# A change to a kernel

A Trainium2 kernel in Tile for eight cores. Each change is traced through the code before it is run; then its result is given, and at the end why.

## The inputs

From the reference program:

~~~python
kernel_name = 'mk_seq_preln_d1_jaxref_r4_00af31'
~~~

The reference program's inputs, by name, type and shape, before any split over the cores:

~~~text
L0_attn_x: bfloat16 [4, 2048, 256]
L0_attn_Wq: bfloat16 [256, 256]
L0_attn_bq: bfloat16 [256]
L0_attn_Wk: bfloat16 [256, 256]
L0_attn_bk: bfloat16 [256]
L0_attn_Wv: bfloat16 [256, 256]
L0_attn_bv: bfloat16 [256]
L0_attn_Wo: bfloat16 [256, 256]
L0_attn_bo: bfloat16 [256]
L0_ffn_W_r: bfloat16 [256, 256]
L0_ffn_W_k: bfloat16 [256, 256]
L0_ffn_W_v: bfloat16 [256, 256]
L0_ffn_mu_r: bfloat16 [256]
L0_ffn_mu_k: bfloat16 [256]
~~~

## The kernel

This version passes the check below.

~~~python
import contextlib
import numpy as np
import concourse.bass as bass
from concourse import mybir
from concourse.masks import make_identity
F32 = mybir.dt.float32
BF16 = mybir.dt.bfloat16
ACT = mybir.ActivationFunctionType
ALU = mybir.AluOpType
AX = mybir.AxisListType
E = 256
H = 16
N = 2048
NQ = 128
NT = 8
NB = 16
HORDER = (0, 2, 4, 6, 1, 3, 5, 7, 8, 10, 12, 14, 9, 11, 13, 15)
STAND_IN = 52.0
def input_shard_spec():
    return {"L0_attn_x": (("core_a", "core_b"), None, None)}
def kernel(tc, ins, outs):
    nc = tc.nc
    x = ins["L0_attn_x"]
    out = outs[0]
    pid = nc.sync.partition_id()
    half = nc.sync.snap(pid % 2)
    own = nc.sync.snap((pid % 2) * 1024)
    pe_half = nc.tensor.snap((nc.tensor.partition_id() % 2) * 128)
    halo = nc.sync.snap(2047 - (pid % 2) * 1024)
    with contextlib.ExitStack() as st:
        cst = st.enter_context(tc.tile_pool(name="cst", bufs=1))
        wk = st.enter_context(tc.tile_pool(name="wk", bufs=2))
        pools = {}
        def psum(name, bufs=1):
            cm = tc.psum_pool(name=name, bufs=bufs, reuse_waits="tile")
            pools[name] = (cm, cm.__enter__())
        def psum_close(name):
            pools.pop(name)[0].__exit__(None, None, None)
        def pt(name, dt, shape=None, tag=None):
            shape = shape or [128, 512 if dt == F32 else 1024]
            return pools[name][1].tile(shape, dt, name=tag or name, tag=tag or name)
        nc.scalar.preload_act_table(ACT.Exp)
        x_sb = cst.tile([128, NB, E], BF16, name="x_sb")
        xq = cst.tile([128, NT, E], BF16, name="xq")
        wnat = {}
        for w in ("L0_attn_Wk", "L0_attn_Wq", "L0_attn_Wv", "L0_attn_Wo", "L0_ffn_W_r", "L0_ffn_W_k", "L0_ffn_W_v"):
            wnat[w] = cst.tile([128, 2, E], BF16, name="n_" + w)
        def load_w(eng, w):
            eng.dma_start(out=wnat[w][:], in_=ins[w][:, :].rearrange("(o p) f -> p o f", p=128))
        xv = x[0, :, :].rearrange("(h b p) f -> p b h f", h=2, p=128)
        def load_x(b0):
            nc.sync.dma_start(out=x_sb[:, b0:b0 + 2, :], in_=xv[:, b0 // 2, :, :])
        def load_xh(b0, nb, h):
            nc.sync.dma_start(out=x_sb[:, b0:b0 + nb, :].rearrange("p (b h) f -> p b h f", h=2)[:, :, h, :],
                              in_=xv[:, b0 // 2:(b0 + nb) // 2, h, :])
        ident = cst.tile([128, 128], BF16, name="ident")
        make_identity(nc, ident[:])
        zt = cst.tile([128, 512], BF16, name="zt")
        nc.vector.memset(zt[:], 0.0)
        load_x(0)
        load_x(2)
        load_w(nc.scalar, "L0_attn_Wk")
        load_w(nc.scalar, "L0_attn_Wq")
        cols = cst.tile([128, 3, 2], BF16, name="cols")
        def load_col(k, vn):
            nc.gpsimd.dma_start(out=cols[:, k, :], in_=ins[vn][:].rearrange("(c p) -> p c", p=128),
                                allow_slow_non_contiguous=True)
        mhalf = cst.tile([128, 4], F32, name="mhalf")
        nc.gpsimd.memset(mhalf[:], -0.5)
        v_aug = cst.tile([128, NB, H, 17], BF16, name="v_aug")
        nc.gpsimd.memset(v_aug[:, :, :, 16:17], 1.0)
        load_col(0, "L0_attn_bq")
        chan = np.arange(128)
        par = (chan // 16) % 2
        hm = np.zeros((128, 8), np.float32)
        hm[chan, chan // 16] = 1.0
        ptab = nc.inline_tensor(np.concatenate([np.stack([1 - par, par], 1), hm], 1).astype(np.float32),
                                name="ptab")
        pm = cst.tile([128, 10], F32, name="pm")
        hmask = pm[:, 2:10]
        load_x(4)
        load_x(6)
        nc.sync.dma_start(out=pm[:], in_=ptab[:, :])
        load_w(nc.scalar, "L0_attn_Wv")
        bv_bc = cst.tile([128, E], BF16, name="bv_bc")
        bo_bc = cst.tile([128, E], BF16, name="bo_bc")
        nc.sync.dma_start(out=bv_bc[:], in_=ins["L0_attn_bv"][:].partition_broadcast(128))
        load_xh(8, 8, 0)
        load_xh(8, 8, 1)
        nc.sync.dma_start(out=xq[:], in_=x[0, bass.ds(own, 1024), :].rearrange("(b p) f -> p b f", p=128))
        hx = cst.tile([1, E], BF16, name="hx")
        nc.sync.dma_start(out=hx[:], in_=x[0, bass.ds(halo, 1), :])
        for w in ("L0_attn_Wo", "L0_ffn_W_r", "L0_ffn_W_k", "L0_ffn_W_v"):
            load_w(nc.sync, w)
        nc.sync.dma_start(out=bo_bc[:], in_=ins["L0_attn_bo"][:].partition_broadcast(128))
        table = nc.inline_tensor(np.array([[0.0], [1.0]], np.float32), name="half_table")
        halff = cst.tile([1, 1], F32, name="halff")
        nc.sync.dma_start(out=halff[:], in_=table[bass.ds(half, 1), :])
        wq = cst.tile([128, 2, 2, 2, 128], BF16, name="wq")
        nc.vector.memset(wq[:], 0.0)
        ones = cst.tile([128, 1], BF16, name="ones")
        rec_all = cst.tile([128, NT, H], F32, name="rec_all")
        rec_h = cst.tile([H, 1], F32, name="rec_h")
        yT = cst.tile([128, 2, NT * NQ + 1], BF16, name="yT")
        NP = 8
        pbuf = [cst.tile([128, 3 * 512], BF16, name=f"pbuf{i}") for i in range(NP)]
        bias_q = cst.tile([128, 2, 2], F32, name="bias_q")
        mu = cst.tile([128, 2, 2], F32, name="mu")
        mu1 = cst.tile([128, 2, 2], F32, name="mu1")
        xb = cst.tile([128, NT, E], F32, name="xb")
        wkT = cst.tile([128, 2, E], BF16, name="wkT")
        wvT = cst.tile([128, 2, E], BF16, name="wvT")
        woT = cst.tile([128, 2, E], BF16, name="woT")
        wrA = cst.tile([128, 2, E], BF16, name="wrA")
        wrB = cst.tile([128, 2, E], BF16, name="wrB")
        wkA = cst.tile([128, 2, E], BF16, name="wkA")
        wkB = cst.tile([128, 2, E], BF16, name="wkB")
        wv2 = cst.tile([128, 2, E], BF16, name="wv2")
        def wt_psum(w, bank):
            for ih in range(2):
                for oh in range(2):
                    nc.tensor.transpose(bank[:, ih * 256 + oh * 128: ih * 256 + oh * 128 + 128],
                                        wnat[w][:, oh, ih * 128:(ih + 1) * 128], ident[:])
            return bank[:, 0:512].rearrange("p (i o) -> p i o", i=2)
        def mbank(dt):
            return pt("m", dt)
        def warm(dst, k):
            for _ in range(k):
                nc.tensor.matmul(dst, lhsT=zt[:, 0:128], rhs=zt[:, 0:dst.shape[-1]], start=True, stop=True)
        def bn(src, npart=128, cnt=[0]):
            cnt[0] += 1
            bs = wk.tile([128, 6], F32, name="bs", tag="bs", bufs=8)
            nc.vector.bn_stats(out=bs[:npart], in_=src)
            return bs
        def rstd(var, n, npart, rs):
            ve = wk.tile([128, 4], F32, name="ve", tag="ve", bufs=4)
            nc.vector.tensor_scalar(out=ve[:npart, :n], in0=var, scalar1=1e-5, scalar2=None, op0=ALU.add)
            nc.gpsimd.tensor_tensor(out=rs, in0=ve[:npart, :n], in1=mhalf[:npart, :n], op=ALU.pow)
        def ln_apply(dst, src, mean, rs):
            nc.vector.tensor_scalar(out=dst, in0=src, scalar1=mean, scalar2=rs, op0=ALU.subtract, op1=ALU.mult)
        kT = cst.tile([128, 2, N], BF16, name="kT")
        qT = cst.tile([128, 2, 2, NT * NQ], BF16, name="qT")
        xnT = cst.tile([128, 2, N], BF16, name="xnT")
        xn_all = cst.tile([128, NB, E], BF16, name="xn_all")
        mv_all = cst.tile([128, NB, 2], F32, name="mv_all")
        rs_all = cst.tile([128, NB], F32, name="rs_all")
        nmr = cst.tile([128, NB], F32, name="nmr")
        bst = {}
        def stats(b):
            bst[b] = bn(x_sb[:, b, :])
        def aggr(b):
            nc.vector.bn_aggr(out=mv_all[:, b, :], in_=bst[b][:])
        def blk_rstd(b0, n):
            rstd(mv_all[:, b0:b0 + n, 1], n, 128, rs_all[:, b0:b0 + n])
        def v_apply(b):
            ln_apply(xn_all[:, b, :], x_sb[:, b, :], mv_all[:, b, 0:1], rs_all[:, b:b + 1])
        def blk_nmr(b0, n):
            sl = slice(b0, b0 + n)
            nc.vector.scalar_tensor_tensor(out=nmr[:, sl], in0=mv_all[:, sl, 0], scalar=-1.0, in1=rs_all[:, sl],
                                           op0=ALU.mult, op1=ALU.mult)
        def p_apply(b):
            nc.gpsimd.tensor_scalar(out=xn_all[:, b, :], in0=x_sb[:, b, :], scalar1=rs_all[:, b:b + 1],
                                    scalar2=nmr[:, b:b + 1], op0=ALU.mult, op1=ALU.add)
        def blk_tr(b0, n, bank, eng="dve"):
            for b in range(n):
                for i in range(2):
                    nc.tensor.transpose(bank[:, i * n * 128 + b * 128: i * n * 128 + b * 128 + 128],
                                        xn_all[:, b0 + b, i * 128:(i + 1) * 128], ident[:])
            dst = xnT[:, :, b0 * 128:(b0 + n) * 128]
            src = bank[:, 0:2 * n * 128].rearrange("p (i c) -> p i c", i=2)
            if eng == "act":
                nc.scalar.copy(dst, src)
            else:
                nc.vector.tensor_copy(dst, src)
        def half_k(G, b0, n, bank, eng="dve"):
            nc_ = n * 128
            for i in range(2):
                nc.tensor.matmul(bank[:, 0:nc_], lhsT=wkT[:, i, G * 128:(G + 1) * 128],
                                 rhs=xnT[:, i, b0 * 128:b0 * 128 + nc_], start=(i == 0), stop=(i == 1))
            dst = kT[:, G, b0 * 128:b0 * 128 + nc_]
            if eng == "act":
                nc.scalar.copy(dst, bank[:, 0:nc_])
            elif eng == "both":
                nc.scalar.copy(dst[:, 0:nc_ // 2], bank[:, 0:nc_ // 2])
                nc.vector.tensor_copy(dst[:, nc_ // 2:], bank[:, nc_ // 2:nc_])
            else:
                nc.vector.tensor_copy(dst, bank[:, 0:nc_])
        def quad_k(qd, G, bank):
            half_k(G, 4 * qd, 4, bank)
        def pair_v(kb, bank):
            for u in range(2):
                for i in range(2):
                    nc.tensor.matmul(bank[:, u * 256:(u + 1) * 256],
                                     lhsT=xnT[:, i, (kb + u) * 128:(kb + u + 1) * 128],
                                     rhs=wvT[:, i, :], start=(i == 0), stop=(i == 1))
            nc.vector.tensor_tensor(
                out=v_aug[:, kb:kb + 2, :, 0:16],
                in0=bank[:, 0:512].rearrange("p (u h d) -> p u h d", u=2, h=H),
                in1=bv_bc[:, :].rearrange("p (h d) -> p h d", h=H).unsqueeze(1).to_broadcast([128, 2, H, 16]),
                op=ALU.add)
        def q_mm(t, e, G, dst):
            for i in range(2):
                nc.tensor.matmul(dst, lhsT=wq[:, i, e, G, :], rhs=xnT[:, i, bass.ds(pe_half + 2 * t * NQ, NQ)],
                                 start=(i == 0), stop=(i == 1))
        def q_proj(t, e, bq):
            for G in range(2):
                q_mm(t, e, G, bq[:, G * NQ:(G + 1) * NQ])
            nc.vector.tensor_tensor(
                out=qT[:, e, :, t * NQ:(t + 1) * NQ], in0=bq[:, 0:2 * NQ].rearrange("p (g c) -> p g c", g=2),
                in1=bias_q[:, e, :].unsqueeze(2).to_broadcast([128, 2, NQ]), op=ALU.add)
        units = [(t, kq, h) for t in range(NT) for kq in range(4) for h in HORDER]
        chunks = [units[i:i + 3] for i in range(0, len(units), 3)]
        NC = len(chunks)
        acc = {}
        stile = {}
        def emit_s(n):
            ch = chunks[n]
            s = stile[n] = pt("s", F32, [128, 3, 512])
            for i in range(4):
                for u, (t, kq, h) in enumerate(ch):
                    G, j, e = h // 8, (h % 8) // 2, h % 2
                    kb = 4 * kq + i
                    nc.tensor.matmul(s[:, u, i * NQ:(i + 1) * NQ],
                                     lhsT=kT[32 * j:32 * j + 32, G, kb * 128:(kb + 1) * 128],
                                     rhs=qT[32 * j:32 * j + 32, e, G, t * NQ:(t + 1) * NQ],
                                     start=True, stop=True)
        def emit_exp(n):
            p_ = pbuf[n % NP]
            nu = len(chunks[n])
            nc.scalar.activation(out=p_[:, 0:nu * 512], in_=stile[n][:, 0:nu, :].rearrange("p u c -> p (u c)"),
                                 func=ACT.Exp, bias=-STAND_IN)
        def emit_pv(n):
            p_ = pbuf[n % NP]
            done = []
            for u, (t, kq, h) in enumerate(chunks[n]):
                first = kq == 0 and h == HORDER[0]
                last = kq == 3 and h == HORDER[-1]
                if first:
                    acc[t] = pt("a", F32)
                for i in range(4):
                    o = (u * 4 + i) * NQ
                    nc.tensor.matmul(acc[t][:, h * 17:(h + 1) * 17], lhsT=p_[:, o:o + 128],
                                     rhs=v_aug[:, 4 * kq + i, h, :], start=first and i == 0, stop=last and i == 3,
                                     skip_group_check=True)
                if last:
                    normalise(t)
                    done.append(t)
            return done
        hs_ = {}
        def warm_acc(k):
            a = acc[max(acc)]
            for _ in range(2 * k):
                nc.tensor.matmul(a[:, 272:512], lhsT=zt[:, 0:128], rhs=zt[:, 0:240], start=False, stop=False,
                                 skip_group_check=True)
        def normalise(t):
            a3 = acc[t][:, 0:H * 17].rearrange("p (h c) -> p h c", h=H)
            nc.vector.reciprocal(rec_all[:, t, :], a3[:, :, 16])
            hs = hs_[t] = wk.tile([128, E], BF16, name="hs", tag="hs")
            nc.vector.tensor_tensor(out=hs[:].rearrange("p (h d) -> p h d", h=H), in0=a3[:, :, 0:16],
                                    in1=rec_all[:, t, :].unsqueeze(2).to_broadcast([128, H, 16]), op=ALU.mult)
        def post(t):
            T = {}
            c0 = t * NQ + 1
            tail = t == NT - 1
            def bank(dt, tag):
                return pt("tl", dt, tag=tag) if tail else mbank(dt)
            def s1():
                bt = bank(BF16, "u0")
                hT = T["hT"] = wk.tile([128, 2, NQ], BF16, name="hT", tag="hT")
                for i in range(2):
                    nc.tensor.transpose(bt[:, i * 128:i * 128 + NQ], hs_[t][:, i * 128:(i + 1) * 128], ident[:])
                nc.vector.tensor_copy(hT[:], bt[:, 0:256].rearrange("p (i c) -> p i c", i=2))
            def s2():
                bo, hT = bank(F32, "u1"), T["hT"]
                for i in range(2):
                    nc.tensor.matmul(bo[:, 0:256], lhsT=hT[:, i, :], rhs=woT[:, i, :], start=(i == 0), stop=(i == 1))
                x1 = T["x1"] = wk.tile([128, E], F32, name="x1", tag="x1", bufs=3)
                nc.vector.tensor_tensor(out=x1[:], in0=bo[:, 0:256], in1=xb[:, t, :], op=ALU.add)
                bs = bn(x1[:])
                mv = T["mv"] = wk.tile([128, 2], F32, name="mv2", tag="mv2")
                rs = T["rs"] = wk.tile([128, 1], F32, name="rs2", tag="rs2")
                nc.vector.bn_aggr(out=mv[:], in_=bs[:])
                rstd(mv[:, 1:2], 1, 128, rs[:])
            def s3():
                y = T["y"] = wk.tile([128, E], BF16, name="y", tag="y")
                for i in range(2 if tail else 1):
                    sl = slice(128 * i, 128 * i + 128) if tail else slice(0, E)
                    ln_apply(y[:, sl], T["x1"][:, sl], T["mv"][:, 0:1], T["rs"][:, 0:1])
            def s4():
                y = T["y"]
                if tail:
                    for i in range(2):
                        bt = pt("tl", BF16, tag=("u2", "u3")[i])
                        nc.tensor.transpose(bt[:, 0:NQ], y[:, i * 128:(i + 1) * 128], ident[:])
                        (nc.vector.tensor_copy, nc.scalar.copy)[i](yT[:, i, c0:c0 + NQ], bt[:, 0:NQ])
                    return
                bt = mbank(BF16)
                for i in range(2):
                    nc.tensor.transpose(bt[:, i * 128:i * 128 + NQ], y[:, i * 128:(i + 1) * 128], ident[:])
                nc.vector.tensor_copy(yT[:, :, c0:c0 + NQ], bt[:, 0:256].rearrange("p (i c) -> p i c", i=2))
            def s5(o):
                bk = bank(F32, ("u4", "u5")[o])
                for q, (wA, sh) in enumerate(((wkB, 0), (wkA, 1))):
                    for i in range(2):
                        nc.tensor.matmul(bk[:, 0:NQ], lhsT=wA[:, i, o * 128:(o + 1) * 128],
                                         rhs=yT[:, i, c0 - 1 + sh:c0 - 1 + sh + NQ],
                                         start=(q == 0 and i == 0), stop=(q == 1 and i == 1))
                if o == 0:
                    T["ka"] = wk.tile([128, 2, NQ], BF16, name="ka", tag="ka")
                u_ = wk.tile([128, NQ], F32, name="u_", tag="u_")
                if tail and o == 1:
                    nc.scalar.activation(out=u_[:], in_=bk[:, 0:NQ], func=ACT.Relu)
                else:
                    nc.vector.tensor_scalar(out=u_[:], in0=bk[:, 0:NQ], scalar1=0.0, scalar2=None, op0=ALU.max)
                nc.vector.tensor_tensor(out=T["ka"][:, o, :], in0=u_[:], in1=u_[:], op=ALU.mult)
            def s6(q):
                if q == 0:
                    T["br"] = bank(F32, "u0")
                wA, sh = ((wrB, 0), (wrA, 1))[q]
                for i in range(2):
                    nc.tensor.matmul(T["br"][:, 0:256], lhsT=yT[:, i, c0 - 1 + sh:c0 - 1 + sh + NQ], rhs=wA[:, i, :],
                                     start=(q == 0 and i == 0), stop=(q == 1 and i == 1))
            def s7():
                th = T["th"] = wk.tile([128, E], F32, name="th", tag="th")
                nc.scalar.activation(out=th[:], in_=T["br"][:, 0:256], func=ACT.Tanh, scale=0.5)
            def s8():
                bv, ka = bank(F32, "u1"), T["ka"]
                for o in range(2):
                    nc.tensor.matmul(bv[:, 0:256], lhsT=ka[:, o, :], rhs=wv2[:, o, :], start=(o == 0), stop=(o == 1))
                mm = wk.tile([128, E], F32, name="mm", tag="mm")
                nc.vector.scalar_tensor_tensor(out=mm[:], in0=T["th"][:], scalar=1.0, in1=bv[:, 0:256],
                                               op0=ALU.add, op1=ALU.mult)
                ob = T["ob"] = cst.tile([128, E], BF16, name=f"ob{t}")
                nc.vector.tensor_tensor(out=ob[:], in0=mm[:], in1=T["x1"][:], op=ALU.add)
            def s9():
                ob = T["ob"]
                ev = cst.tile([128, 8, E], BF16, name=f"ev{t}")
                with tc.collective(replica_groups=[list(range(8))], shared_outs=[ev[:]], sems=1) as cc:
                    (recv,) = cc.sems
                    inc = cc.remote_dma_broadcast_einops(ev[:], ob[:], remote_sem=recv, repeat="R p f -> S p R f")
                    cc.wait_inc(recv, inc, acquire=[ev[:]])
                ov = out[:, :, :].rearrange("b n f -> (b n) f").rearrange("(r n) f -> n r f", r=8)
                nc.sync.dma_start(out=ov[t * NQ:(t + 1) * NQ], in_=ev[:])
            d = 7 if t == 0 else 0
            return [(1, s1), (2, s2), (4, s3), (5, s4), (8 + d, lambda: s5(0)), (9 + d, lambda: s5(1)), (10 + d, lambda: s6(0)),
                    (11 + d, lambda: s6(1)), (12 + d, s7), (13 + d, s8), (14 + d, s9)]
        X = {}
        def h_q():
            b = mbank(F32)
            for G in range(2):
                for e in range(2):
                    for i in range(2):
                        nc.tensor.matmul(b[:, G:G + 1], lhsT=wq[:, i, e, G, :], rhs=xnT[:, i, N - 1:N],
                                         start=(e == 0 and i == 0), stop=(e == 1 and i == 1))
            qh = wk.tile([128, 2], F32, name="qh", tag="qh", bufs=1)
            nc.vector.scalar_tensor_tensor(out=qh[:], in0=cols[:, 0, :], scalar=4.0, in1=b[:, 0:2], op0=ALU.mult, op1=ALU.add)
            X["qd"] = wk.tile([128, 2, 8], BF16, name="qd", tag="qd", bufs=1)
            for G in range(2):
                nc.vector.tensor_scalar(out=X["qd"][:, G, :], in0=hmask, scalar1=qh[:, G:G + 1],
                                        scalar2=None, op0=ALU.mult)
        def h_s(part):
            if part == 0:
                X["s"] = mbank(F32)
            b = X["s"]
            for kb in range(8 * part, 8 * part + 8):
                for G in range(2):
                    nc.tensor.matmul(b[:, kb * 16 + G * 8:kb * 16 + G * 8 + 8], lhsT=kT[:, G, kb * 128:(kb + 1) * 128],
                                     rhs=X["qd"][:, G, :], start=True, stop=True)
        def h_exp():
            X["p"] = wk.tile([128, NB, H], BF16, name="ph", tag="ph", bufs=1)
            nc.scalar.activation(out=X["p"][:].rearrange("p k h -> p (k h)"), in_=X["s"][:, 0:256], func=ACT.Exp,
                                 bias=-STAND_IN)
        def h_pv(part):
            if part == 0:
                X["o"] = mbank(F32)
            b = X["o"]
            for kb in range(4 * part, 4 * part + 4):
                nc.tensor.matmul(b[0:H, 0:272], lhsT=X["p"][:, kb, :], rhs=v_aug[:, kb, :, :].rearrange("p h c -> p (h c)"),
                                 start=(kb == 0), stop=(kb == NB - 1))
            if part < 3:
                return
            o3 = b[0:H, 0:272].rearrange("p (h c) -> p h c", h=H)
            dg = wk.tile([H, H], F32, name="dg", tag="dg", bufs=1)
            nc.vector.tensor_tensor(out=dg[:], in0=o3[:, :, 16], in1=ident[0:H, 0:H], op=ALU.mult)
            nc.vector.tensor_reduce(out=rec_h[:], in_=dg[:], axis=AX.X, op=ALU.add)
            nc.vector.reciprocal(rec_h[:], rec_h[:])
            X["h"] = wk.tile([H, H, 16], BF16, name="hh", tag="hh", bufs=1)
            nc.vector.scalar_tensor_tensor(out=X["h"][:], in0=o3[:, :, 0:16], scalar=rec_h[:, 0:1],
                                           in1=ident[0:H, 0:H].unsqueeze(2).to_broadcast([H, H, 16]), op0=ALU.mult, op1=ALU.mult)
        def h_c():
            b = mbank(F32)
            for i in range(2):
                nc.tensor.matmul(b[:, i:i + 1], lhsT=X["h"][:, 8 * i:8 * i + 8, :].rearrange("p h d -> p (h d)"),
                                 rhs=ones[0:H, 0:1], start=True, stop=True)
            X["hc"] = wk.tile([128, 2], BF16, name="hc", tag="hc", bufs=1)
            nc.vector.tensor_copy(X["hc"][:], b[:, 0:2])
        def h_o():
            b = mbank(F32)
            for i in range(2):
                nc.tensor.matmul(b[0:1, 0:256], lhsT=X["hc"][:, i:i + 1], rhs=woT[:, i, :], start=(i == 0), stop=(i == 1))
            x1 = X["x1"] = wk.tile([1, E], F32, name="x1h", tag="x1h", bufs=1)
            nc.vector.tensor_tensor(out=x1[:], in0=b[0:1, 0:256], in1=bo_bc[0:1, :], op=ALU.add)
            nc.vector.tensor_tensor(out=x1[:], in0=x1[:], in1=hx[:], op=ALU.add)
            bs = bn(x1[:], 1)
            mv = X["mv"] = wk.tile([1, 2], F32, name="mvh", tag="mvh", bufs=1)
            rs = X["rs"] = wk.tile([1, 1], F32, name="rsh", tag="rsh", bufs=1)
            nc.vector.bn_aggr(out=mv[:], in_=bs[0:1])
            rstd(mv[:, 1:2], 1, 1, rs[:])
        def h_y():
            y = X["y"] = wk.tile([1, E], BF16, name="yh", tag="yh", bufs=1)
            ln_apply(y[:], X["x1"][:], X["mv"][:, 0:1], X["rs"][:, 0:1])
            X["m"] = wk.tile([1, 1], BF16, name="hf", tag="hf", bufs=1)
            nc.vector.tensor_copy(X["m"][:], halff[:])
        def h_t():
            b = mbank(F32)
            for i in range(2):
                nc.tensor.matmul(b[:, i:i + 1], lhsT=X["y"][:, i * 128:(i + 1) * 128], rhs=X["m"][:], start=True, stop=True)
            nc.vector.tensor_copy(yT[:, :, 0:1], b[:, 0:2].unsqueeze(2))
        ET = mybir.EngineType
        late = {}
        early = {}
        def later(n, f):
            late.setdefault(n, []).append(f)
        def w_late(k):
            a = wt_psum(("L0_attn_Wo", "L0_ffn_W_r", "L0_ffn_W_k", "L0_ffn_W_v")[k], mbank(BF16))
            if k == 0:
                nc.vector.tensor_copy(woT[:], a)
            elif k == 3:
                nc.vector.tensor_scalar(out=wv2[:], in0=a, scalar1=0.5, scalar2=None, op0=ALU.mult)
            else:
                A, B = ((wrA, wrB), (wkA, wkB))[k - 1]
                for i in range(2):
                    nc.vector.tensor_scalar(out=A[:, i, :], in0=a[:, i, :], scalar1=mu[:, k - 1, i:i + 1], scalar2=None, op0=ALU.mult)
                    nc.vector.tensor_scalar(out=B[:, i, :], in0=a[:, i, :], scalar1=mu1[:, k - 1, i:i + 1], scalar2=None, op0=ALU.mult)
        with tc.manual_schedule(engines={ET.PE, ET.Activation, ET.DVE, ET.Pool}):
            psum("pro")
            pro = {k: pt("pro", dt, tag=k) for k, dt in (("bq", F32), ("wm", F32), ("wk", BF16), ("wq", BF16), ("ra", BF16),
                                                         ("rb", BF16), ("ka", F32), ("wv", BF16))}
            wmt = pro["wm"]
            nc.tensor.matmul(wmt[:, 0:128], lhsT=zt[:, 0:128], rhs=zt[:, bass.ds(pe_half, 128)], start=True, stop=True)
            warm(wmt[:], 5)
            for b0 in (0, 2):
                stats(b0)
                stats(b0 + 1)
                aggr(b0)
                aggr(b0 + 1)
                blk_rstd(b0, 2)
            a = wt_psum("L0_attn_Wk", pro["wk"])
            nc.scalar.copy(wkT[:], a)
            a = wt_psum("L0_attn_Wq", pro["wq"])
            for e in range(2):
                nc.scalar.mul(wq[:, :, e, :, :].rearrange("p i G (j e d) -> p i (G j) e d", e=2, d=16)[:, :, :, e, :],
                              a.rearrange("p i (m e d) -> p i m e d", e=2, d=16)[:, :, :, e, :], 4.0)
            v_apply(0)
            v_apply(1)
            v_apply(2)
            v_apply(3)
            warm(wmt[:], 2)
            blk_tr(0, 2, pro["ra"], "act")
            for e in range(2):
                nc.vector.tensor_scalar(out=bias_q[:, e, :], in0=cols[:, 0, :], scalar1=pm[:, e:e + 1], scalar2=4.0,
                                        op0=ALU.mult, op1=ALU.mult)
            stats(4)
            blk_tr(2, 2, pro["rb"], "dve")
            half_k(0, 0, 2, pro["ka"], "act")
            bq = pro["bq"]
            q_mm(0, 0, 0, bq[:, 0:NQ])
            q_mm(0, 1, 0, bq[:, 2 * NQ:3 * NQ])
            nc.vector.tensor_scalar(out=qT[:, 0, 0, 0:NQ], in0=bq[:, 0:NQ], scalar1=bias_q[:, 0, 0:1], scalar2=None, op0=ALU.add)
            half_k(0, 2, 2, pt("pro", F32, tag="wm"), "both")
            a = wt_psum("L0_attn_Wv", pro["wv"])
            nc.scalar.copy(wvT[:], a)
            nc.vector.tensor_scalar(out=qT[:, 1, 0, 0:NQ], in0=bq[:, 2 * NQ:3 * NQ], scalar1=bias_q[:, 1, 0:1], scalar2=None,
                                    op0=ALU.add)
            psum_close("pro")
            psum("a")
            psum("m")
            psum("s", 2)
            emit_s(0)
            stats(5)
            stats(6)
            stats(7)
            for b in range(4, 8):
                aggr(b)
            blk_rstd(4, 4)
            def abank():
                return pt("a", F32)
            def first():
                bq2 = abank()
                q_mm(0, 0, 1, bq2[:, 0:NQ])
                q_mm(0, 1, 1, bq2[:, NQ:2 * NQ])
                nc.vector.tensor_tensor(out=qT[:, :, 1, 0:NQ], in0=bq2[:, 0:2 * NQ].rearrange("p (e c) -> p e c", e=2),
                                        in1=bias_q[:, :, 1:2].to_broadcast([128, 2, NQ]), op=ALU.add)
                quad_k(0, 1, mbank(F32))
            def st_pair(b):
                for k in range(2):
                    stats(b + k)
                for k in range(2):
                    aggr(b + k)
            def prep(qd, nv=0):
                b0 = 4 * qd
                blk_nmr(b0, 4)
                for b in range(b0, b0 + 4 - nv):
                    p_apply(b)
                for b in range(b0 + 4 - nv, b0 + 4):
                    v_apply(b)
            def misc_consts():
                nc.gpsimd.memset(ones[:], 1.0)
                nc.vector.tensor_copy(mu[:], cols[:, 1:3, :])
                nc.vector.tensor_scalar(out=mu1[:], in0=mu[:], scalar1=-1.0, scalar2=1.0, op0=ALU.mult, op1=ALU.add)
            def xb_add(t):
                nc.gpsimd.tensor_tensor(out=xb[:, t, :], in0=xq[:, t, :], in1=bo_bc[:], op=ALU.add)
            def tr4(qd):
                bank = mbank(BF16)
                blk_tr(4 * qd, 4, bank)
            later(0, first)
            later(2, lambda: prep(1, 2))
            later(2, lambda: st_pair(8))
            later(3, lambda: tr4(1))
            later(3, lambda: st_pair(10))
            later(3, lambda: blk_rstd(8, 4))
            early[4] = lambda: quad_k(1, 0, mbank(F32))
            later(4, lambda: pair_v(0, abank()))
            later(5, lambda: prep(2))
            later(5, lambda: pair_v(2, mbank(F32)))
            later(5, lambda: pair_v(4, abank()))
            later(6, lambda: quad_k(1, 1, mbank(F32)))
            later(6, lambda: st_pair(12))
            later(7, lambda: tr4(2))
            later(8, lambda: quad_k(2, 0, mbank(F32)))
            later(8, lambda: st_pair(14))
            later(8, lambda: blk_rstd(12, 4))
            later(9, lambda: pair_v(6, mbank(F32)))
            later(10, lambda: pair_v(8, mbank(F32)))
            later(10, lambda: prep(3))
            later(11, lambda: quad_k(2, 1, mbank(F32)))
            later(12, lambda: tr4(3))
            later(13, lambda: quad_k(3, 0, mbank(F32)))
            later(14, lambda: pair_v(10, mbank(F32)))
            later(15, lambda: pair_v(12, mbank(F32)))
            later(16, lambda: quad_k(3, 1, mbank(F32)))
            later(17, lambda: pair_v(14, mbank(F32)))
            later(11, lambda: load_col(1, "L0_ffn_mu_r"))
            later(11, lambda: load_col(2, "L0_ffn_mu_k"))
            later(14, misc_consts)
            for t in range(NT):
                later(15 + t, lambda t=t: xb_add(t))
            for t in range(1, NT):
                b0 = {1: 1, 2: 19}.get(t, (64 * (t - 1)) // 3)
                for e in range(2):
                    later(b0 + 17 + e, lambda t=t, e=e: q_proj(t, e, mbank(F32)))
            for k, n in enumerate((24, 27, 28, 35)):
                later(n, lambda k=k: w_late(k))
            for n, f in ((20, h_q), (21, lambda: h_s(0)), (22, lambda: h_s(1)), (23, h_exp), (30, lambda: h_pv(0)),
                         (31, lambda: h_pv(1)), (32, lambda: h_pv(2)), (33, lambda: h_pv(3)), (34, h_c), (35, h_o),
                         (37, h_y), (38, h_t)):
                later(n, f)
            pv = 0
            fill = {n: 2 if n < 3 else 1 for n in range(18)}
            for n in range(NC + 1):
                if n < NC:
                    emit_exp(n)
                if n in early:
                    early[n]()
                if n + 1 < NC:
                    emit_s(n + 1)
                lag = 6 if n < 18 else max(1, 6 - (n - 18) // 2)
                while pv <= n - lag:
                    for t in emit_pv(pv):
                        for k, f in post(t):
                            later(n + k, f)
                    pv += 1
                for f in late.pop(n, []):
                    f()
                if n in fill:
                    if pv == 0:
                        warm(abank()[:], fill[n])
                    else:
                        warm_acc(fill[n])
                if n == NC - 1:
                    psum_close("s")
                    psum("tl")
            for n in sorted(late):
                for f in late[n]:
                    f()
            for name in ("tl", "m", "a"):
                psum_close(name)
~~~

## The check

Each version is built for the chip and then run in the instruction-level simulator with its race detector on. The run must end, and the outputs must be finite and agree with the reference within bounds. A version can fail by a data race, a semaphore race, a deadlock, NaN or inf, wrong values, a read of memory that it has not written, or a refusal by the build. The simulator fills memory that was never written with NaN and refuses most reads of bytes that still belong to an earlier tile. Tile gives a tile its slot at its first write; tiles of one tag take their slots in the order in which the code first writes them, while other ready work may be reordered; a deadlock over slots is found when the kernel is built.

## Change 1, to the kernel above

~~~diff
--- before.py
+++ after.py
@@ -102,7 +102,7 @@
         rec_all = cst.tile([128, NT, H], F32, name="rec_all")
         rec_h = cst.tile([H, 1], F32, name="rec_h")
         yT = cst.tile([128, 2, NT * NQ + 1], BF16, name="yT")
-        NP = 8
+        NP = 10
         pbuf = [cst.tile([128, 3 * 512], BF16, name=f"pbuf{i}") for i in range(NP)]
         bias_q = cst.tile([128, 2, 2], F32, name="bias_q")
         mu = cst.tile([128, 2, 2], F32, name="mu")
@@ -517,46 +517,46 @@
             later(2, lambda: prep(1, 2))
             later(2, lambda: st_pair(8))
             later(3, lambda: tr4(1))
-            later(3, lambda: st_pair(10))
-            later(3, lambda: blk_rstd(8, 4))
             early[4] = lambda: quad_k(1, 0, mbank(F32))
-            later(4, lambda: pair_v(0, abank()))
-            later(5, lambda: prep(2))
-            later(5, lambda: pair_v(2, mbank(F32)))
-            later(5, lambda: pair_v(4, abank()))
+            later(4, lambda: st_pair(10))
+            later(4, lambda: blk_rstd(8, 4))
+            later(5, lambda: pair_v(0, abank()))
             later(6, lambda: quad_k(1, 1, mbank(F32)))
-            later(6, lambda: st_pair(12))
+            later(6, lambda: prep(2, 2))
             later(7, lambda: tr4(2))
+            later(7, lambda: pair_v(2, abank()))
             later(8, lambda: quad_k(2, 0, mbank(F32)))
-            later(8, lambda: st_pair(14))
-            later(8, lambda: blk_rstd(12, 4))
-            later(9, lambda: pair_v(6, mbank(F32)))
-            later(10, lambda: pair_v(8, mbank(F32)))
-            later(10, lambda: prep(3))
+            later(9, lambda: st_pair(12))
+            later(9, lambda: pair_v(4, mbank(F32)))
+            later(10, lambda: st_pair(14))
+            later(10, lambda: blk_rstd(12, 4))
             later(11, lambda: quad_k(2, 1, mbank(F32)))
-            later(12, lambda: tr4(3))
-            later(13, lambda: quad_k(3, 0, mbank(F32)))
-            later(14, lambda: pair_v(10, mbank(F32)))
-            later(15, lambda: pair_v(12, mbank(F32)))
+            later(12, lambda: prep(3, 2))
+            later(12, lambda: pair_v(6, mbank(F32)))
+            later(13, lambda: tr4(3))
+            later(14, lambda: quad_k(3, 0, mbank(F32)))
+            later(15, lambda: pair_v(8, mbank(F32)))
             later(16, lambda: quad_k(3, 1, mbank(F32)))
-            later(17, lambda: pair_v(14, mbank(F32)))
+            later(17, lambda: pair_v(10, mbank(F32)))
+            later(20, lambda: pair_v(12, mbank(F32)))
+            later(21, lambda: pair_v(14, mbank(F32)))
             later(11, lambda: load_col(1, "L0_ffn_mu_r"))
             later(11, lambda: load_col(2, "L0_ffn_mu_k"))
             later(14, misc_consts)
             for t in range(NT):
                 later(15 + t, lambda t=t: xb_add(t))
             for t in range(1, NT):
-                b0 = {1: 1, 2: 19}.get(t, (64 * (t - 1)) // 3)
-                for e in range(2):
-                    later(b0 + 17 + e, lambda t=t, e=e: q_proj(t, e, mbank(F32)))
-            for k, n in enumerate((24, 27, 28, 35)):
+                b0 = (64 * (t - 1)) // 3
+                for n, e in zip({1: (18, 19), 2: (27, 30)}.get(t, (b0 + 17, b0 + 18)), range(2)):
+                    later(n, lambda t=t, e=e: q_proj(t, e, mbank(F32)))
+            for k, n in enumerate((26, 31, 39, 40)):
                 later(n, lambda k=k: w_late(k))
-            for n, f in ((20, h_q), (21, lambda: h_s(0)), (22, lambda: h_s(1)), (23, h_exp), (30, lambda: h_pv(0)),
-                         (31, lambda: h_pv(1)), (32, lambda: h_pv(2)), (33, lambda: h_pv(3)), (34, h_c), (35, h_o),
-                         (37, h_y), (38, h_t)):
+            for n, f in ((22, h_q), (23, lambda: h_s(0)), (24, lambda: h_s(1)), (25, h_exp), (33, lambda: h_pv(0)),
+                         (34, lambda: h_pv(1)), (35, lambda: h_pv(2)), (36, lambda: h_pv(3)), (37, h_c), (38, h_o),
+                         (40, h_y), (41, h_t)):
                 later(n, f)
             pv = 0
-            fill = {n: 2 if n < 3 else 1 for n in range(18)}
+            fill = {n: 2 if n < 3 else 1 for n in range(46) if n not in (5, 7)}
             for n in range(NC + 1):
                 if n < NC:
                     emit_exp(n)
@@ -564,7 +564,7 @@
                     early[n]()
                 if n + 1 < NC:
                     emit_s(n + 1)
-                lag = 6 if n < 18 else max(1, 6 - (n - 18) // 2)
+                lag = 8 if n < 22 else max(1, 8 - (n - 22) // 2)
                 while pv <= n - lag:
                     for t in emit_pv(pv):
                         for k, f in post(t):
~~~

### Trace

1. Hunks in order.
- `NP = 10`: two more `pbuf` tiles of 3 × 512 bf16, 3072 bytes each. `emit_exp` and `emit_pv` index them by `n % NP`.
- `later(3..21, ...)`: new trip numbers for `st_pair`, `blk_rstd`, `prep`, `tr4`, `quad_k` and `pair_v`. Touches tags "m" and "a", `x_sb`, `xnT`, `kT`, `v_aug`.
- `q_proj` trips: t=1 at 18 and 19, t=2 at 27 and 30, the rest at `b0 + 17` and `b0 + 18`.
- `w_late` at 26, 31, 39, 40.
- Halo steps at 22 to 25 and 33 to 41.
- `fill` covers n up to 45 except 5 and 7, through `warm_acc` or `warm(abank()[:], ...)`.
- `lag = 8 if n < 22 else max(1, 8 - (n - 22) // 2)`: sets which trip emits each PV chunk, and so when `post(t)` is queued.

2. `pbuf`. Does `emit_exp(n)` overwrite a slot whose reader comes later? At the start of trip n the greatest emitted chunk is n-9 while lag is 8. `emit_exp(10)` writes `pbuf[0]`, and chunk 0 was emitted at trip 8. Trip 21 writes the slot of chunk 11, emitted at trip 19. The lag only shrinks afterwards, so the reader always precedes the writer. The space grows by 6144 bytes; the largest pieces are `ev` (32768 bytes over eight tiles) and `pbuf` (30720), and the sum with the rest stays roughly 40 KiB under the limit. Ten slots are enough.

3. Keys. Is each `kT` piece written before `emit_s`, which runs for n+1 at trip n ahead of the late list?
- kq=1 begins at unit 16, chunk 5, emitted at trip 4. `early[4]` runs `quad_k(1, 0, ...)` just before it. Unit 24 is chunk 8, emitted at trip 7, and `quad_k(1, 1, ...)` is at 6.
- kq=2: unit 32 is chunk 10, trip 9, against `quad_k(2, 0)` at 8. Unit 40 is chunk 13, trip 12, against 11.
- kq=3: unit 48 is chunk 16, trip 15, against 14. Unit 56 is chunk 18, trip 17, against 16.
- The sources: `blk_rstd(8, 4)` at 4, `prep(2, 2)` at 6, `tr4(2)` at 7; `blk_rstd(12, 4)` at 10, `prep(3, 2)` at 12, `tr4(3)` at 13. Each follows what it reads.

4. Values. Chunk 0 is emitted at trip 8 and reads `v_aug` blocks 0 to 3, written by `pair_v(0)` at 5 and `pair_v(2)` at 7. Chunk 5 reads blocks 4 to 7 at trip 13; the writes are at 9 and 12. Chunk 10 reads blocks 8 to 11 at trip 18; the writes are at 15 and 17. Chunk 16 needs blocks 12 to 15: at trip 23 the lag is 8 (up to chunk 15), at trip 24 it is 7 (up to chunk 17), so it goes at 24, after 20 and 21. All are covered.

5. Queries and weights. t=1 starts at unit 64, chunk 21, `emit_s` at trip 20; `q_proj` is at 18 and 19. t=2 starts in chunk 42, trip 41, against 27 and 30. t=7 starts at unit 448, chunk 149, trip 148, against 145 and 146. `woT` comes at 26, before its users; `wkA` and `wkB` at 39 and `wv2` at 40 must precede `s5` and `s8`, whose trips are found next.

6. When is `post(0)` queued? The last unit of t=0 is 63, the first of chunk 21. At trip 26, lag = 8 - 4//2 = 6, reaching chunk 20. At trip 27, lag = 8 - 5//2 = 6, reaching chunk 21. So `post(0)` is queued with n=27 and `d = 7 if t == 0 else 0`:
- s1 28, s2 29, s3 31, s4 32, s5 42 and 43, `s6(0)` 44, `s6(1)` 45, s7 46, s8 47.
The weights at 39 and 40 and `h_t` at 41 precede s5 at 42.

7. When is `post(1)` queued? Its last unit is 127, in chunk 42 (units 126 to 128). From trip 36 the lag is 1, so chunk 42 goes at trip 43. Hence s1 of t=1 is at 44 and its s2 at 45.

8. Does any "m" tile stay open across another first write? `psum("m")` has `bufs=1`, and `mbank` always takes tag "m".
- `X["s"]`: opened at 23, written again at 24, read by `h_exp` at 25. Nothing else takes "m" in 23 to 25; `w_late(0)` is at 26.
- `X["o"]`: 33 to 36. The neighbours are s4 at 32 and `h_c` at 37, so it is clear.
- `T["br"]` of t=0: opened by `T["br"] = bank(F32, "u0")` in `s6(0)` at 44. `tail` is false, so this is `mbank`. It is accumulated into by `s6(1)` at 45 and read by `in_=T["br"][:, 0:256]` in s7 at 46.
In `late[44]` the t=0 entry was appended at trip 27 and the t=1 entry at trip 43, so `s6(0)` runs first and s1 of t=1 second. That s1 does `bt = bank(BF16, "u0")`, again `mbank`, and its first write is a `nc.tensor.transpose`.

9. Follow this. The one slot of "m" is held by `br`. The transpose of s1 for t=1 must wait until every access of `br` has ended, including the `s6(1)` matmuls and the Tanh. The `s6(1)` matmuls are PE instructions emitted at trip 45, after the transpose. `with tc.manual_schedule(engines={ET.PE, ...})` names PE, so its queue follows the written order. The transpose waits for matmuls that sit behind it on the same queue. At trip 45, `s6(1)` does not take a new tile; it writes the old `T["br"]`. The cycle is closed.

10. Did the old timing meet this? There lag at trip 24 was 6 - 6//2 = 3, so chunk 21 went at 24 and `br` lived over 41 to 43. `post(1)` was queued at 43 with s1 at 44, after the Tanh at 43. The new lag slides t=0 by three trips while t=1 stays at 43, which makes the overlap.

11. The remaining place, `fill`. For n below 8, `pv` is 0 and `warm(abank()[:], ...)` makes a short-lived tile; `pair_v` on "a" at 5 and 7 closes within its call. From 8 on, `warm_acc` writes columns 272 to 511 of `acc[max(acc)]` with `start=False` and zero operands. PV uses columns 0 to 271 only, and the tile's first matmul has already run. At 27 `acc[1]` opens in chunk 21 after `normalise(0)`; at 43 `acc[2]` opens in chunk 42. Neither is harmed by the zeros.

12. Weighing. The data order of keys, values, queries and weights holds. The single fault is the "m" slot at trip 44: s1 of t=1 asks for the bank while `br` of t=0 still has its `s6(1)` writes and s7 read ahead. It does not depend on timing, since PE order is fixed and there is one slot. The forecast is a deadlock over a slot, expected to be found when the kernel is built.

Verdict before the run: it deadlocks (chance of passing: 4 in 100).

### Result

The version deadlocked.

~~~text
concourse.bass_interp.DeadlockException: Deadlock detected!
Tile m_1930 (needed by I-1932, InstMatmult from kernel.py::271) is waiting for a slot of tag 'm' (without tag= or offset=, a tile's tag is its name) of pool 'm' (bufs=1); all of that tag's slots are held by m_1927.
If the tiles on a line above must be live at the same time, raise bufs= for their tag or give some of them another tag.
Core 0, ins I-1933, InstMatmult from kernel.py::271 deadlocked waiting for instruction I-1932, InstMatmult from kernel.py::271 to start in instruction I-1933
Core 0, ins I-1934, InstTensorCopy from kernel.py::272 deadlocked waiting for instruction I-1933, InstMatmult from kernel.py::271 to complete in instruction I-1934
Core 0, ins I-1934, InstTensorCopy from kernel.py::272 deadlocked waiting for instruction I-1932, InstMatmult from kernel.py::271 to complete in instruction I-1934
Core 0, ins I-1935, InstMatmult from kernel.py::253 deadlocked waiting for instruction I-1933, InstMatmult from kernel.py::271 to start in instruction I-1935
Core 0, ins I-1936, InstMatmult from kernel.py::253 deadlocked waiting for instruction I-1935, InstMatmult from kernel.py::253 to start in instruction I-1936
Core 0, ins I-1939, InstMatmult from kernel.py::223 deadlocked waiting for instruction I-1936, InstMatmult from kernel.py::253 to start in instruction I-1939
Core 0, ins I-1940, InstMatmult from kernel.py::223 deadlocked waiting for instruction I-1939, InstMatmult from kernel.py::223 to start in instruction I-1940
Core 0, ins I-1941, InstMatmult from kernel.py::223 deadlocked waiting for instruction I-1940, InstMatmult from kernel.py::223 to start in instruction I-1941
Core 0, ins I-1942, InstMatmult from kernel.py::223 deadlocked waiting for instruction I-1940, InstMatmult from /opt
~~~

## Trying a fix

Steps 8 and 9 found this fault. I-1932 and I-1933 (line 271) are the transposes of s1 for t=1, whose tile m_1930 waits for the slot held by m_1927, the `br` of t=0. I-1934 is the copy of s1; the message is cut at its end. The whole life of `br` has to precede s1.

~~~diff
--- before.py
+++ after.py
@@ -342,5 +342,5 @@
                 ov = out[:, :, :].rearrange("b n f -> (b n) f").rearrange("(r n) f -> n r f", r=8)
                 nc.sync.dma_start(out=ov[t * NQ:(t + 1) * NQ], in_=ev[:])
-            d = 7 if t == 0 else 0
+            d = 5 if t == 0 else 0
             return [(1, s1), (2, s2), (4, s3), (5, s4), (8 + d, lambda: s5(0)), (9 + d, lambda: s5(1)), (10 + d, lambda: s6(0)),
                     (11 + d, lambda: s6(1)), (12 + d, s7), (13 + d, s8), (14 + d, s9)]
@@ -554,5 +554,5 @@
             for n, f in ((22, h_q), (23, lambda: h_s(0)), (24, lambda: h_s(1)), (25, h_exp), (33, lambda: h_pv(0)),
                          (34, lambda: h_pv(1)), (35, lambda: h_pv(2)), (36, lambda: h_pv(3)), (37, h_c), (38, h_o),
-                         (40, h_y), (41, h_t)):
+                         (39, h_y), (40, h_t)):
                 later(n, f)
             pv = 0
~~~

With d=5, s5 of t=0 runs at 40 and 41, s6 at 42 and 43, and s7 at 44, listed before s1 of t=1, so `br` has no later user. Moving `h_y` to 39 and `h_t` to 40 keeps column 0 of `yT` written before `s5(0)`, since trip 40 lists `h_t` first. Weights arrive at 31, 39 and 40. `X["s"]` and `X["o"]` stay clear, and no space is added. A hidden second fault is the remaining risk. Chance of passing: 93 in 100.

The patched version passed the check.

The run confirms that with `d = 5`, `h_y` at 39 and `h_t` at 40 the version builds and passes; the patched version was not run on a chip. The patch cures the fault for the check. It gives up the trip between `h_o` and `h_y` and two trips of delay before `s5`. "has to precede s1" is too strong: `d = 12` would put `br` at 49 to 51, after `s4` at 48, though no run tested it.

## Why change 1 failed

The rule comes from the message and the code: a one-slot tag cannot be asked for while an access of the holder is queued behind the asker on the same in-order queue. In the passing kernel chunk 21 went at trip 24, so `br` lived over 41 to 43 and `s1` of t=1 came at 44. No line enforced that gap; only the trip numbers did.

On a chip. The build stops while the instructions are being ordered, so no program exists and nothing reaches a chip.

The trace in hindsight. The forecast was right. Step 9 decided it, resting on the trip numbers of steps 6 and 7, which hold when recounted: lag 6 at trip 27 reaches chunk 21, and `s6(0)` and `s1` of t=1 both fall at 44.

The result settles that the cycle is met and found while instructions are ordered. The trace named no second fault, and none showed after the repair. That the key, value and weight orders are sound is supported by the patched version passing with them unchanged. No step rested on left-out lines.

To carry over. When a pipeline lag or trip offset is changed, recompute the trips at which each multi-trip tile is opened and last accessed. Where all slots of its tag are held, check that no first write of a further tile of that tag stands ahead of an access on which a holder's release depends, on the same in-order queue or through a chain of waits across queues.
